# Feed-forward work spread over all four head pairs of a chunk, with the stores of finished chunks moved to match

A Trainium2 kernel in raw Bass, reviewed for correctness before it was run.

## The reference

~~~python
import numpy as np
import jax
import jax.numpy as jnp
def _softmax(x, axis=-1):
    return jax.nn.softmax(x, axis=axis)
def _gelu(x):
    return jax.nn.gelu(x, approximate=True)
def _silu(x):
    return jax.nn.silu(x)
def _sigmoid(x):
    return jax.nn.sigmoid(x)
def _layernorm(x, axis=-1, eps=1e-05):
    m = jnp.mean(x, axis=axis, keepdims=True)
    v = jnp.var(x, axis=axis, keepdims=True)
    return (x - m) / jnp.sqrt(v + eps)
def _scatter_add(tgt, idx, src, axis=0):
    return tgt.at[idx].add(src)
def _segment_sum(src, seg, n):
    return jax.ops.segment_sum(src, seg, n)
kernel_name = 'mk_seq_preln_d1_jaxref_r4_6cd3c4'
def setup_inputs(seed: int=0):
    np.random.seed(seed)
    _w = jnp.asarray
    def _L0_attn_setup():
        import jax, jax.numpy as jnp
        import numpy as np
        D_MODEL = 512
        N_QUERY = 4
        N_HEAD = 8
        D_HEAD = D_MODEL // (N_QUERY * N_HEAD)
        D_KV = D_HEAD * N_HEAD
        BATCH, SEQ = (2, 512)
        key = jax.random.key(seed)
        ks = jax.random.split(key, 5)
        w_scale = 1.0 / np.sqrt(D_MODEL).astype(np.float32)
        x = jax.random.normal(ks[0], (BATCH, SEQ, D_MODEL), jnp.float32)
        Wq = jax.random.normal(ks[1], (D_MODEL, D_MODEL), jnp.float32) * w_scale
        Wk = jax.random.normal(ks[2], (D_KV, D_MODEL), jnp.float32) * w_scale
        Wv = jax.random.normal(ks[3], (D_KV, D_MODEL), jnp.float32) * w_scale
        memory = jax.random.normal(ks[4], (D_KV, D_KV), jnp.float32) * 0.02
        memory_norm = jnp.ones((D_KV, 1), jnp.float32)
        memory_weight = jnp.ones((1,), jnp.float32)
        return dict(x=x, Wq=Wq, Wk=Wk, Wv=Wv, memory=memory, memory_norm=memory_norm, memory_weight=memory_weight)
    _L0_attn_in = _L0_attn_setup()
    def _L0_ffn_setup():
        import jax, jax.numpy as jnp
        import numpy as np
        _FP8_DTYPE = jnp.float8_e4m3fn
        _FP8_MAX = 448.0
        key = jax.random.key(seed)
        k_x, k_w = jax.random.split(key)
        B, S, IN, OUT = (2, 2048, 512, 512)
        x = jax.random.normal(k_x, (B, S, IN), dtype=jnp.float32)
        w_f32 = jax.random.normal(k_w, (OUT, IN), dtype=jnp.float32) * 0.02
        weight = w_f32.astype(_FP8_DTYPE)
        weight_scale = jnp.asarray(1.5, dtype=jnp.float32)
        input_scale = jnp.asarray(0.75, dtype=jnp.bfloat16)
        return {'x': x, 'weight': weight, 'weight_scale': weight_scale, 'input_scale': input_scale}
    _L0_ffn_in = _L0_ffn_setup()
    _d = {'L0_attn_x': _L0_attn_in['x'], 'L0_attn_Wq': _L0_attn_in['Wq'], 'L0_attn_Wk': _L0_attn_in['Wk'], 'L0_attn_Wv': _L0_attn_in['Wv'], 'L0_attn_memory': _L0_attn_in['memory'], 'L0_attn_memory_norm': _L0_attn_in['memory_norm'], 'L0_attn_memory_weight': _L0_attn_in['memory_weight'], 'L0_ffn_weight': _L0_ffn_in['weight'], 'L0_ffn_weight_scale': _L0_ffn_in['weight_scale'], 'L0_ffn_input_scale': _L0_ffn_in['input_scale']}
    _x0 = _d['L0_attn_x']
    _d['L0_attn_x'] = jax.random.normal(jax.random.fold_in(jax.random.key(seed), 1), (2, 2048, 512), dtype=_x0.dtype)
    del _x0
    return _d
def reference(L0_attn_x, L0_attn_Wq, L0_attn_Wk, L0_attn_Wv, L0_attn_memory, L0_attn_memory_norm, L0_attn_memory_weight, L0_ffn_weight, L0_ffn_weight_scale, L0_ffn_input_scale):
    def _L0_attn_ref(x, Wq, Wk, Wv, memory, memory_norm, memory_weight):
        import jax, jax.numpy as jnp
        import numpy as np
        D_MODEL = 512
        N_QUERY = 4
        N_HEAD = 8
        D_HEAD = D_MODEL // (N_QUERY * N_HEAD)
        D_KV = D_HEAD * N_HEAD
        BATCH, SEQ = (2, 512)
        b, s, d = x.shape
        q = x @ Wq.T
        k = x @ Wk.T
        v = x @ Wv.T
        qh = q.reshape(b, s, N_QUERY, N_HEAD, D_HEAD)
        kh = k.reshape(b, s, N_HEAD, D_HEAD)
        vh = v.reshape(b, s, N_HEAD, D_HEAD)
        scale = np.float32(1.0 / np.sqrt(np.float32(D_HEAD)))
        scores = jnp.einsum('bsqhd,bthd->bqhst', qh, kh) * scale
        probs = jax.nn.softmax(scores, axis=-1)
        a_dot = jnp.einsum('bqhst,bthd->bsqhd', probs, vh)
        a_dot = a_dot.reshape(b, s, N_QUERY * N_HEAD, D_HEAD)
        sigma_q = jax.nn.elu(q.reshape(b, s, N_QUERY, D_KV))
        a_mem = sigma_q @ memory / (sigma_q @ memory_norm)
        a_mem = a_mem.reshape(b, s, N_QUERY * N_HEAD, D_HEAD)
        w = jax.nn.sigmoid(memory_weight)
        out = a_dot * (1.0 - w) + a_mem * w
        return out.reshape(b, s, D_MODEL)
    def _L0_ffn_ref(x, weight, weight_scale, input_scale):
        import jax, jax.numpy as jnp
        import numpy as np
        _FP8_DTYPE = jnp.float8_e4m3fn
        _FP8_MAX = 448.0
        orig_dtype = x.dtype
        w = weight.astype(orig_dtype) * weight_scale.astype(orig_dtype)
        s_f32 = input_scale.astype(jnp.float32)
        x_scaled = x.astype(jnp.float32) / s_f32
        x_fp8 = jnp.clip(x_scaled, -_FP8_MAX, _FP8_MAX).astype(_FP8_DTYPE)
        x_qdq = x_fp8.astype(orig_dtype) * s_f32.astype(orig_dtype)
        return jnp.einsum('bsi,oi->bso', x_qdq, w)
    x = L0_attn_x
    x = x + _L0_attn_ref(_layernorm(x, axis=-1), L0_attn_Wq, L0_attn_Wk, L0_attn_Wv, L0_attn_memory, L0_attn_memory_norm, L0_attn_memory_weight)
    x = x + _L0_ffn_ref(_layernorm(x, axis=-1), L0_ffn_weight, L0_ffn_weight_scale, L0_ffn_input_scale)
    return x
_drawn_inputs = setup_inputs
def setup_inputs(seed=0):
    import zlib
    import numpy as np
    out = dict(_drawn_inputs(seed))
    spreads = {'L0_attn_memory_norm': (1.0, 0.2)}
    factors = {'L0_attn_Wk': 2.805, 'L0_attn_Wv': 2.705}
    for name, (base, spread) in spreads.items():
        noise = np.random.default_rng([zlib.crc32(name.encode()), seed]).standard_normal(out[name].shape)
        drawn = base * np.exp(spread * noise) if base else spread * noise
        out[name] = jnp.asarray(drawn.astype(out[name].dtype))
    for name, factor in factors.items():
        out[name] = (out[name] * factor).astype(out[name].dtype)
    return out
~~~

## The kernel before

This version passed the check below.

Parts that the change does not touch are left out, as marked.

~~~python
from contextlib import ExitStack
import concourse.bass as bass
import numpy as np
from concourse import mybir
from concourse.alu_op_type import AluOpType as ALU
F32 = mybir.dt.float32
BF16 = mybir.dt.bfloat16
I32 = mybir.dt.int32
U8 = mybir.dt.uint8
ACT = mybir.ActivationFunctionType
AX = mybir.AxisListType
MAX_OVER_PARTITIONS = bass.bass_isa.ReduceOp.max
P = 128
BATCH, SEQ, DM = 2, 2048, 512
HEADS, QG, DH = 8, 4, 16
KV = HEADS * DH
CH = 512
CPB = SEQ // CH
NG = BATCH * CPB
TPC = CH // P
KT = DM // P
NT = NG * TPC
ST = SEQ // P
VW = 32
SPLIT = 3
Q_PART = (0, 0, 0, 1, 1, 2)
K_PART = (0, 1, 2, 0, 1, 0)
TERMS = len(Q_PART)
ROWS = TERMS * DH
AUG = ROWS + SPLIT
SCALE = DH ** -0.5
LN_EPS = 1e-5
FP8_MAX = 448.0
ONE_FREE, TWO_FREE, THREE_FREE = 1, 2, 3
STRIPS = QG * ST
UNIT = 2
UNITS = STRIPS // UNIT
UNITS_OF_TILE = QG // UNIT
SLOTS = 3
PSLOTS = 8
GUARD_MARGIN = 1.02
GUARD_LIMIT = 130.0 / (SCALE * GUARD_MARGIN)
GUARD_OFFSET = 3.0 / SCALE
FFN_AT = tuple(range(11, 11 + 4 * TPC, 2))
MEMORY_AT = 2
W_TURN_AT = UNITS - 4 * KT
FFN_AT = tuple(range(11, 11 + 4 * TPC, 2))
def units_since(u):
    return SLOTS if u >= SLOTS else u + UNITS - max(w for w in range(UNITS) if w % SLOTS == u)
def attention_ffn(nc, x, Wq, Wk, Wv, memory, memory_norm, memory_weight, weight, weight_scale, input_scale, out,
                  q_aug, k_aug, v_aug, guard):
    x_tiles = x.rearrange("(t p) d -> p t d", p=P)
    out_tiles = out.rearrange("(t p) d -> p t d", p=P)
    with ExitStack() as ctx:
        def sb(name, shape, dt):
            return ctx.enter_context(nc.sbuf_tensor(name, shape, dt))
        def sem(name):
            return ctx.enter_context(nc.semaphore(name))
        ps = ctx.enter_context(nc.psum_tensor("ps", [P, 8, 512], F32))
        resid = sb("resid", [P, NT, DM], F32)
        ident = sb("ident", [P, P], F32)
        ident_bf = sb("ident_bf", [P, P], BF16)
        head_ones = sb("head_ones", [P, P], BF16)
        minus_half = sb("minus_half", [P, TPC], F32)
        eps = sb("eps", [P, TPC], F32)
        half = sb("half", [P, 2 * BATCH], F32)
        k_sum = sb("k_sum", [P, NG], F32)
        k_total = sb("k_total", [P, BATCH], F32)
        k_mean_sq = sb("k_mean_sq", [P, BATCH], BF16)
        wT_ffn = sb("wT_ffn", [P, KT, DM], BF16)
        scalars = sb("scalars", [P, 10], F32)
        mem_w, e_neg, one_plus, w_mem, w_dot, ws_col, s_col, inv_s, sw = (scalars[:, i:i + 1] for i in range(9))
        s_raw = sb("s_raw", [P, 1], BF16)
        q_st = sb("q_st", [P, 2, QG * CH], BF16)
# ... lines 75 to 211 left out
        def _(sp):
# ... lines 213 to 225 left out
            def store_parts(c, it, last):
                for par in range(2):
# ... lines 228 to 230 left out
                    for o in range(QG + 1):
# ... lines 232 to 234 left out
                        for r in range(TERMS):
# ... lines 236 to 242 left out
                            sp.dma_start(dst, src).then_inc(parts_stored[o], 16)
                    sp.wait_ge(v_tile_ready, c + par + 1 + ONE_FREE)
                    sp.dma_start(v_dst(c + par), v_tiles[:, par, :, :, :].rearrange("p h t w -> p h (t w)"))\
                        .then_inc(v_stored[par], 16)
# ... lines 247 to 293 left out
            bound_too_wide = sp.value_load(wide[0:1, 0:1], min_val=0, max_val=1)
            with sp.If(bound_too_wide):
                for par in range(2):
                    sp.wait_ge(operands_loaded[par], 64)
                with sp.Fori(0, NG) as g:
                    for h in range(HEADS):
                        n = g * HEADS + h
                        sp.wait_ge(gm_stored, 16 * n + 16)
                        load_qk(n, g, h, 0, gm_loaded)
                        sp.wait_ge(gm_split, n + 1)
                        sp.dma_start(guard[bass.ds(n, 1), :, :].rearrange("a i (u p) -> u (a i) p", p=P),
                                     gm_parts[:, :, :]).then_inc(gm_stored, 16)
                sp.wait_ge(gm_stored, 16 * (NG * HEADS + 1))
                load_qk(0, 0, 0, 0, gm_loaded)
                for h in range(2):
                    load_guard(h, h, gm_loaded)
                sp.wait_ge(gm_loaded, 32 * (NG * HEADS + 2))
            def load_block(g, h):
                n = g * HEADS + h
                par = h % 2
                sp.wait_ge(pv_done, (n - 1) * ST)
                load_qk(n, g, h, par, operands_loaded[par])
                load_v(g, h, par)
                load_guard(n, par, operands_loaded[par])
            for h in range(2, HEADS):
                load_block(0, h)
            with sp.Fori(1, NG) as g:
                for h in range(HEADS // 2):
                    load_block(g, h)
                sp.wait_ge(y_ready, g * TPC + ONE_FREE)
                sp.dma_start(out_tiles[:, bass.ds((g - 1) * TPC, TPC), :], y_out[:, :, :]).then_inc(y_stored, 16)
                for h in range(HEADS // 2, HEADS):
                    load_block(g, h)
            for t in range(TPC):
                sp.wait_ge(y_ready, (NG - 1) * TPC + t + 1 + ONE_FREE)
                sp.dma_start(out_tiles[:, NT - TPC + t, :], y_out[:, t, :]).then_inc(y_stored, 16)
            sp.wait_ge(y_stored, 16 * (NG + TPC))
        @block.gpsimd
        def _(pool_e):
            pool_e.memset(ident[:, :], 0.0).then_inc(zeros_set, 1)
            pool_e.memset(ident_bf[:, :], 0.0).then_inc(zeros_set, 1)
            pool_e.memset(head_ones[:, :], 1.0).then_inc(zeros_set, 1)
            pool_e.wait_ge(zeros_set, 3)
            for m in (ident, ident_bf):
                pool_e.affine_select(out=m[:, :], in_=m[:, :], compare_op=ALU.not_equal, fill=1.0, base=0,
                                     pattern=[[-1, P]], channel_multiplier=1).then_inc(consts_set, 1)
            blocks = head_ones[:, :].rearrange("p (a b) -> p a b", b=DH)
            pool_e.affine_select(out=blocks, in_=blocks, compare_op=ALU.is_ge, fill=0.0, base=0,
                                 pattern=[[-DH, HEADS], [0, DH]], channel_multiplier=1).then_inc(zeros_set, 1)
            pool_e.wait_ge(zeros_set, 4)
            pool_e.affine_select(out=blocks, in_=blocks, compare_op=ALU.is_ge, fill=0.0, base=DH - 1,
                                 pattern=[[DH, HEADS], [0, DH]], channel_multiplier=-1).then_inc(consts_set, 1)
            pool_e.memset(minus_half[:, :], -0.5).then_inc(consts_set, 1)
            pool_e.memset(half[:, :], 0.5).then_inc(consts_set, 1)
# ... lines 348 to 356 left out
            def rstd_of(c, par):
                pool_e.wait_ge(moments_ready, c + 1)
                pool_e.tensor_tensor(var_eps[:, :], moments[:, par, :, 1], eps[:, :], ALU.add)\
                    .then_inc(eps_added, 1)
                pool_e.wait_ge(eps_added, c + 1)
                pool_e.tensor_tensor(rstd[:, par, :], var_eps[:, :], minus_half[:, :], ALU.pow).then_inc(rstd_ready, 1)
            def bound_roots(b):
                pool_e.wait_ge(bound_in, 2 * b + 2)
                pool_e.tensor_tensor(bound[:, 4:6, b:b + 1], bound[:, 2:4, b:b + 1], half[:, 0:2].unsqueeze(2), ALU.pow)\
                    .then_inc(bound_root, 1)
            def chunk(c, par, last, first_guard=False):
                for o in range(QG + 1):
                    if o == 2 and not last:
# ... lines 370 to 396 left out
            with pool_e.Fori(0, NG) as g:
                pool_e.wait_ge(f_moments, g + 1)
                pool_e.tensor_tensor(var_eps[:, :], moments[:, 0, :, 1], eps[:, :], ALU.add).then_inc(f_eps, 1)
                pool_e.wait_ge(f_eps, g + 1)
                pool_e.tensor_tensor(rstd[:, 0, :], var_eps[:, :], minus_half[:, :], ALU.pow).then_inc(f_rstd, 1)
                pool_e.wait_ge(f_rstd, g + 1)
        @block.scalar
        def _(act):
# ... lines 405 to 419 left out
            for j in range(3 * KT // 2):
# ... lines 421 to 426 left out
                act.activation(dst, src, ACT.Copy).then_inc(w_copied, 1)
            def copy_xnT(c, par, ks, first=False):
                if not first:
                    act.wait_ge(v_proj_ready, c)
# ... lines 431 to 433 left out
            def exp_neg(c, par, o):
                act.wait_ge(pj_read, c * QG + o + 1 + ONE_FREE)
                act.activation(epos[:, o % 2, :], neg[:, o % 2, :], ACT.Exp, scale=-1.0).then_inc(epos_ready, 1)
            def second_part(c, par, o):
                act.wait_ge(rest_ready, c * (QG + 1) + o + 1 + TWO_FREE)
                act.activation(parts[:, o, 1, :], r32[:, (par * (QG + 1) + o) % 2, :], ACT.Copy).then_inc(part2_ready, 1)
            def chunk(c, par, last):
# ... lines 441 to 455 left out
                second_part(c, par, QG)
                act.wait_ge(v_proj_ready, c + 1 + ONE_FREE)
                act.wait_ge(v_stored[par], (c - par) * 8 + 16)
                act.wait_ge(scal, 4)
# ... lines 460 to 469 left out
            with act.Fori(0, NG * HEADS // 2) as pair:
                for v in range(2 * UNITS):
                    act.wait_ge(scores_ready, pair * (2 * UNITS) + v + 1)
                    act.activation(probs[:, v % PSLOTS, :],
                                   sc[v % UNITS % SLOTS][:, :, :].rearrange("p a b -> p (a b)"), ACT.Exp,
                                   scale=SCALE).then_inc(probs_ready, 1)
            for t in range(TPC):
                act.wait_ge(xq_turned, (NG - 1) * TPC + t + 1)
                act.activation(last_xqT[:, t, :, :].rearrange("p k s -> p (k s)"), last_ffn_tp[t % 2], ACT.Copy)\
                    .then_inc(xqT_ready, 1)
        @block.tensor
        def _(pe):
# ... lines 482 to 505 left out
            def memory_products(c, q):
                pe.wait_ge(sigma_ready, c * QG + q + 1 + TWO_FREE)
                pe.wait_ge(am_used, c * QG + q + ONE_FREE)
                for t in range(TPC):
                    last = pe.matmul(am[:, t // 2, t % 2, :], sigma[:, q, t * P:t * P + P], mem_aug[:, :],
                                     start=True, stop=True)
                last.then_inc(am_ready, 1)
            def mean_key_norm(b):
                pe.wait_ge(k_mean_ready, b + 1)
                pe.matmul(k_norm[b], head_ones[:, :], k_mean_sq[:, b:b + 1], start=True, stop=True).then_inc(k_mean_norm, 1)
            def chunk(c, par, first_chunk=False, first_guard=False, last_chunk=False):
                for o in range(QG + 1):
                    if o == 1:
                        pe.wait_ge(p32_ready, c * (QG + 1) + TWO_FREE)
                    else:
                        pe.wait_ge(pj_read, c * QG + max(o - 1, 0) + ONE_FREE)
                    for k in range(KT):
                        if o == 0:
# ... lines 524 to 557 left out
            mean_key_norm(1)
            pe.wait_ge(am_used, (NG - 1) * QG + ONE_FREE)
            pe.wait_ge(v_tile_ready, NG + ONE_FREE)
            pe.wait_ge(wide_ready, 1)
            bound_too_wide = pe.value_load(wide[0:1, 0:1], min_val=0, max_val=1)
            with pe.If(bound_too_wide):
                with pe.Fori(0, NG * HEADS) as n:
                    pe.wait_ge(gm_loaded, n * 32 + 32)
                    for u in range(QG * TPC):
                        pe.wait_ge(gm_scores_used, n * (QG * TPC) + u + ONE_FREE)
                        for c4 in range(CPB):
                            last = pe.matmul(ps[:, c4, :], q_st[0:ROWS, 0, u * P:u * P + P],
                                             k_st[0:ROWS, 0, c4 * CH:c4 * CH + CH], start=True, stop=True)
                        last.then_inc(gm_scores, 1)
                    pe.wait_ge(gm_scores_used, n * (QG * TPC) + QG * TPC + ONE_FREE)
                    pe.transpose(ps[0:QG * TPC, 6, 0:P], row_max[:, :], ident[:, :]).then_inc(gm_turned, 1)
                pe.wait_ge(gm_loaded, 32 * (NG * HEADS + 2))
            def scores(n, par, u):
                pe.wait_ge(probs_ready, n * UNITS + u - units_since(u) + 1 + THREE_FREE)
                for x in range(UNIT):
                    j, q = divmod(UNIT * u + x, QG)
                    last = pe.matmul(sc[u % SLOTS][:, x, :], k_st[0:AUG, par, j * P:j * P + P],
                                     q_st[0:AUG, par, q * CH:q * CH + CH], start=True, stop=True)
                last.then_inc(scores_ready, 1)
            def weigh_v(n, par, u):
                if u % UNITS_OF_TILE == UNITS_OF_TILE - 1:
                    j = u // UNITS_OF_TILE
                    slot = (par * UNITS + UNITS_OF_TILE * j) % PSLOTS
                    by_place = probs[:, slot:slot + UNITS_OF_TILE, :]\
                        .rearrange("p u (q t c s) -> p c (u q t) s", q=UNIT, t=TPC, c=P // VW)
                    for c in range(P // VW):
                        last = pe.matmul(acc[par][VW * c:VW * c + VW, :].rearrange("v (i s) -> v i s", s=VW),
                                         v_st[:, par, j, :], by_place[:, c, :, :], start=(j == 0), stop=(j == ST - 1))
                    last.then_inc(pv_done, 1)
            def ffn_turn(g, t):
                if t == 0:
                    pe.wait_ge(xq_ready, g + 1)
                pe.wait_ge(y_ready, g * TPC + t + ONE_FREE)
                for k in range(KT):
                    last = pe.transpose(ffn_tp[:, k * P:k * P + P], xq[:, t, k * P:k * P + P], ident_bf[:, :])
                last.then_inc(xq_turned, 1)
            def ffn_product(g, t):
                pe.wait_ge(xqT_ready, g * TPC + t + 1)
                for k in range(KT):
                    last = pe.matmul(ffn_ps, xqT[:, k, :], wT_ffn[:, k, :], start=(k == 0), stop=(k == KT - 1))
                last.then_inc(ffn_ready, 1)
            def last_memory_products(i):
                q, half_q = divmod(i, 2)
                pe.wait_ge(sigma_ready, NG * QG + TWO_FREE)
                pe.wait_ge(am_used, (NG - 1) * QG + i + ONE_FREE)
                for t in range(2):
                    tokens = (2 * half_q + t) * P
                    last = pe.matmul(last_am[:, t, :], sigma[:, q, tokens:tokens + P], mem_aug[:, :], start=True, stop=True)
                last.then_inc(am_ready, 1)
            def turn_ffn_weight(k):
                if k == 0:
                    pe.wait_ge(dec, 8)
                    pe.wait_ge(acc_read, 1 + TWO_FREE)
                pe.wait_ge(wf_copied, k)
                for a in range(KT):
                    last = pe.transpose(ffn_tp[:, a * P:a * P + P], w_val[:, a, k * P:k * P + P], ident_bf[:, :])
                last.then_inc(wf_turned, 1)
            def pair(n0, trip, first=False, weight_read=False, ffn_g=None, ffn_read=None):
                for par in range(2):
                    n = n0 + par
                    pe.wait_ge(operands_loaded[par], trip * 64 + 64)
                    for u in range(UNITS):
                        if u == 0 and not (first and par == 0):
                            pe.wait_ge(probs_ready, n * UNITS - SLOTS + 1 + THREE_FREE)
                            weigh_v(n - 1, 1 - par, UNITS - SLOTS)
                        scores(n, par, u)
                        if u >= SLOTS:
                            if u == SLOTS:
                                pe.wait_ge(acc_read, n + 1)
                                if first and par == 1:
                                    pe.wait_ge(am_used, (NG + 1) * QG + ONE_FREE)
                                if weight_read and par == 0:
                                    pe.wait_ge(wf_copied, KT)
                                if ffn_read is not None and par == 0:
                                    pe.wait_ge(y_ready, ffn_read)
                            weigh_v(n, par, u - SLOTS)
                        elif u > 0 and not (first and par == 0):
                            weigh_v(n - 1, 1 - par, UNITS + u - SLOTS)
                        if first and par == 0:
                            if u % 2 == 0 and 0 <= u - MEMORY_AT < 4 * QG:
                                last_memory_products((u - MEMORY_AT) // 2)
                        if first and par == 1 and u >= W_TURN_AT and (u - W_TURN_AT) % 4 == 0:
                            turn_ffn_weight((u - W_TURN_AT) // 4)
                        if ffn_g is not None and par == 1 and u in FFN_AT:
                            step = FFN_AT.index(u)
                            if step == 0:
                                pe.wait_ge(acc_read, n + TWO_FREE)
                            (ffn_turn, ffn_product)[step % 2](ffn_g, step // 2)
            pairs = HEADS // 2
            pair(0, 0, first=True)
            with pe.Fori(1, pairs) as hp:
                pair(2 * hp, hp, weight_read=True)
            with pe.Fori(1, NG) as g:
                pair(g * HEADS, g * pairs, ffn_g=g - 1)
                with pe.Fori(1, pairs) as hp:
                    pair(g * HEADS + 2 * hp, g * pairs + hp, ffn_read=g * TPC + ONE_FREE)
            last_n = NG * HEADS - 1
            for u in range(UNITS - SLOTS, UNITS):
                pe.wait_ge(probs_ready, last_n * UNITS + u + 1 + THREE_FREE)
                weigh_v(last_n, 1, u)
            def last_ffn_turn(t):
                pe.wait_ge(xq_ready, NG + t)
                if t >= 2:
                    pe.wait_ge(xqT_ready, (NG - 1) * TPC + t - 1)
                for k in range(KT):
                    last = pe.transpose(last_ffn_tp[t % 2][:, k * P:k * P + P], xq[:, t, k * P:k * P + P], ident_bf[:, :])
                last.then_inc(xq_turned, 1)
            def last_ffn_product(t):
                pe.wait_ge(xqT_ready, (NG - 1) * TPC + t + 1)
                for k in range(KT):
                    last = pe.matmul(last_ffn[t], last_xqT[:, t, k, :], wT_ffn[:, k, :], start=(k == 0), stop=(k == KT - 1))
                last.then_inc(ffn_ready, 1)
            for t in range(0, TPC, 2):
                last_ffn_turn(t)
                last_ffn_turn(t + 1)
                last_ffn_product(t)
                last_ffn_product(t + 1)
        @block.vector
        def _(dve):
            dve.sem_inc(rest_ready, TWO_FREE)
            dve.sem_inc(sigma_ready, TWO_FREE)
            dve.sem_inc(am_used, ONE_FREE)
            dve.sem_inc(acc_read, TWO_FREE)
            dve.sem_inc(n2_used, ONE_FREE)
            dve.sem_inc(gm_scores_used, ONE_FREE)
            dve.sem_inc(y_ready, ONE_FREE)
            def statistics(c):
                for t in range(TPC):
# ... lines 691 to 708 left out
            dve.wait_ge(e_neg_ready, 1)
            dve.tensor_scalar(one_plus, e_neg, 1.0, None, ALU.add).then_inc(scal, 1)
            dve.wait_ge(scal, 1)
            dve.reciprocal(w_mem, one_plus).then_inc(scal, 1)
            dve.wait_ge(scal, 2)
            dve.tensor_scalar(w_dot, w_mem, -1.0, 1.0, ALU.mult, ALU.add).then_inc(scal, 1)
            dve.tensor_scalar(mem_aug[:, 0:KV], mem_aug[:, 0:KV], w_mem, None, ALU.mult).then_inc(scal, 1)
            dve.tensor_copy(s_col, s_raw[:, :]).then_inc(scal, 1)
            dve.wait_ge(scal, 5)
            dve.reciprocal(inv_s, s_col).then_inc(scal, 1)
            dve.tensor_tensor(sw, s_col, ws_col, ALU.mult).then_inc(scal, 1)
            def finish(c, par, o):
                i = c * (QG + 1) + o
# ... lines 722 to 725 left out
                if o < QG:
                    dve.wait_ge(epos_ready, c * QG + o + 1)
                    dve.scalar_tensor_tensor(sigma[:, o, :], epos[:, o % 2, :], -1.0, relu[:, o % 2, :],
                                             ALU.add, ALU.add).then_inc(sigma_ready, 1)
                dve.wait_ge(n2_ready, i + 1)
                dve.tensor_reduce(norm2[:, bass.ds(c, 1), o], n2, AX.X, ALU.max).then_inc(n2_used, 1)
            def memory_part(c, q):
                dve.wait_ge(am_ready, c * QG + q + 1)
# ... lines 734 to 740 left out
            GUARD_STEPS = 10
            def guard_sums(b):
                dve.wait_ge(n2_used, (b + 1) * CPB * (QG + 1) + ONE_FREE)
                chunks, step = slice(b * CPB, (b + 1) * CPB), b * GUARD_STEPS
                dve.tensor_reduce(k_total[:, b:b + 1], k_sum[:, chunks], AX.X, ALU.add).then_inc(gd, 1)
                dve.tensor_reduce(bound[:, 0, b:b + 1], norm2[:, chunks, 0:QG], AX.XY, ALU.max).then_inc(gd, 1)
                dve.tensor_reduce(bound[:, 1, b:b + 1], norm2[:, chunks, QG], AX.X, ALU.max).then_inc(gd, 1)
                dve.wait_ge(gd, step + 1)
                dve.scalar_tensor_tensor(k_mean_sq[:, b:b + 1], k_total[:, b:b + 1], 1.0 / SEQ ** 2, k_total[:, b:b + 1],
                                         ALU.mult, ALU.mult).then_inc(k_mean_ready, 1)
                dve.wait_ge(gd, step + 3)
                dve.tensor_tensor(bound[:, 2, b:b + 1], bound[:, 0, b:b + 1], bound[:, 1, b:b + 1], ALU.mult).then_inc(bound_in, 1)
            def guard_products(b):
                dve.wait_ge(k_mean_norm, b + 1)
                dve.tensor_tensor(bound[:, 3, b:b + 1], bound[:, 0, b:b + 1], k_norm[b], ALU.mult).then_inc(bound_in, 1)
            def guard_value(b):
                step = b * GUARD_STEPS + 3
                dve.wait_ge(bound_root, b + 1)
                dve.tensor_tensor(bound[:, 6, b:b + 1], bound[:, 4, b:b + 1], bound[:, 5, b:b + 1], ALU.add).then_inc(range_ready, 1)
                dve.tensor_tensor(bound[:, 7, b:b + 1], bound[:, 4, b:b + 1], bound[:, 5, b:b + 1], ALU.subtract).then_inc(gd, 1)
                dve.wait_ge(gd, step + 1)
                dve.tensor_scalar(bound[:, 8, b:b + 1], bound[:, 7, b:b + 1], -GUARD_MARGIN / 2, GUARD_OFFSET, ALU.mult, ALU.add)\
                    .then_inc(gd, 1)
                dve.wait_ge(gd, step + 2)
                dve.tensor_copy(guard_bf[:, b, 0:1], bound[:, 8, b:b + 1]).then_inc(gd, 1)
                dve.wait_ge(gd, step + 3)
                dve.tensor_tensor(guard_rest[:, b:b + 1], bound[:, 8, b:b + 1], guard_bf[:, b, 0:1], ALU.subtract).then_inc(gd, 1)
                dve.wait_ge(gd, step + 4)
                dve.tensor_copy(guard_bf[:, b, 1:2], guard_rest[:, b:b + 1]).then_inc(gd, 1)
                dve.wait_ge(gd, step + 5)
                dve.tensor_tensor(guard_bf[:, b, 2:3], guard_rest[:, b:b + 1], guard_bf[:, b, 1:2], ALU.subtract).then_inc(gd, 1)
                dve.wait_ge(gd, step + 6)
                dve.tensor_copy(guard_parts[:, b, :], guard_bf[:, b, :]).then_inc(gd, 1)
            def fill_guard_rows(b):
# ... lines 775 to 779 left out
                for i in range(SPLIT):
                    dve.tensor_scalar(guard_rows[:, i, :], ones_row[:, :], guard_parts[:, b, i:i + 1], None, ALU.mult)\
                        .then_inc(guard_rows_ready, 1)
            def chunk(c, par, first_chunk=False, first_guard=False, last_chunk=False):
                for o in range(QG + 1):
                    i = c * (QG + 1) + o
# ... lines 786 to 829 left out
            dve.wait_ge(gd, BATCH * GUARD_STEPS + 1)
            dve.tensor_scalar(wide[:, :], widest[:, :], GUARD_LIMIT, None, ALU.is_gt).then_inc(wide_ready, 1)
            fill_guard_rows(1)
            dve.wait_ge(wide_ready, 1)
            bound_too_wide = dve.value_load(wide[0:1, 0:1], min_val=0, max_val=1)
            with dve.If(bound_too_wide):
                with dve.Fori(0, NG * HEADS) as n:
# ... lines 837 to 840 left out
                    turned = ps[0:QG * TPC, 6, 0:P]
                    dve.tensor_scalar(gm_parts[:, 0, :], turned, -1.0, None, ALU.mult).then_inc(gm_step, 1)
                    dve.wait_ge(gm_step, n * 3 + 1)
                    dve.scalar_tensor_tensor(gm_rest[:, :], turned, -1.0, gm_parts[:, 0, :], ALU.mult, ALU.subtract)\
# ... lines 845 to 863 left out
            dve.wait_ge(dec, 1)
            dve.tensor_scalar(sign, mag, 128.0, 128.0, ALU.is_ge, ALU.mult).then_inc(dec, 1)
            dve.wait_ge(dec, 2)
            dve.tensor_tensor(mag, mag, sign, ALU.subtract).then_inc(dec, 1)
            dve.wait_ge(dec, 3)
            dve.tensor_scalar(mag.bitcast(I32), mag, 960.0, 2.0 ** 20, ALU.add, ALU.mult).then_inc(dec, 1)
            dve.wait_ge(dec, 4)
            dve.tensor_scalar(twice, mag, 2.0, -2.0 ** -6, ALU.mult, ALU.add).then_inc(dec, 1)
            dve.wait_ge(dec, 5)
            dve.tensor_tensor(mag, mag, twice, ALU.min).then_inc(dec, 1)
            dve.tensor_scalar(sign, sign, -2.0 / 128.0, 1.0, ALU.mult, ALU.add).then_inc(dec, 1)
            dve.wait_ge(dec, 7)
            dve.tensor_tensor(w_val[:, :, :], mag, sign, ALU.mult).then_inc(dec, 1)
            def copy_ffn_weight():
                for k in range(KT):
                    dve.wait_ge(wf_turned, k + 1)
                    dve.tensor_copy(wT_ffn[:, k, :], ffn_tp).then_inc(wf_copied, 1)
            def add_head(n, par, g, h):
                dve.wait_ge(pv_done, n * ST + ST)
                dve.transpose(by_token[:, :, :, :].rearrange("p q t v -> p (q t v)"), acc[par]).then_inc(acc_read, 1)
# ... lines 884 to 889 left out
                dve.wait_ge(head_out_ready, n + 1)
                cols = resid[:, bass.ds(g * TPC, TPC), :].rearrange("p t (q f) -> p q t f", q=QG)[:, :, :, bass.ds(h * DH, DH)]
                dve.tensor_tensor(cols, cols, head_out[:, :, :, :], ALU.add)
            def chunk_moments(g):
                dve.drain()
                for t in range(TPC):
                    dve.bn_stats(stats[:, t, :], resid[:, bass.ds(g * TPC + t, 1), :].rearrange("p a d -> p (a d)"))
                dve.drain()
                for t in range(TPC):
                    last = dve.bn_aggr(moments[:, 0, t, :], stats[:, t, :])
                last.then_inc(f_moments, 1)
                dve.wait_ge(f_rstd, g + 1)
                dve.tensor_scalar(rstd_s[:, :], rstd[:, 0, :], inv_s, None, ALU.mult).then_inc(f_step, 1)
                dve.wait_ge(f_step, g * 6 + 1)
            def round_to_float8(g):
                chunk_moments(g)
                xs, big = work[:, 0:4, :], work[:, 4:8, :]
                for t in range(TPC):
                    last = dve.tensor_scalar(work[:, t, :], resid[:, bass.ds(g * TPC + t, 1), :].rearrange("p a d -> p (a d)"),
                                             moments[:, 0, t, 0:1], rstd_s[:, t:t + 1], ALU.subtract, ALU.mult)
                last.then_inc(f_step, 1)
                dve.wait_ge(f_step, g * 6 + 2)
                dve.tensor_scalar(xs, xs, FP8_MAX, -FP8_MAX, ALU.min, ALU.max).then_inc(f_step, 1)
                dve.wait_ge(f_step, g * 6 + 3)
                dve.tensor_scalar(big.bitcast(I32), xs.bitcast(I32), 0x7F800000, None, ALU.bitwise_and).then_inc(f_step, 1)
                dve.wait_ge(f_step, g * 6 + 4)
                dve.tensor_scalar(big, big, 2.0 ** -6, 1.5 * 2.0 ** 20, ALU.max, ALU.mult).then_inc(f_step, 1)
                dve.wait_ge(f_step, g * 6 + 5)
                dve.tensor_tensor(xs, xs, big, ALU.add).then_inc(f_step, 1)
                dve.wait_ge(f_step, g * 6 + 6)
                dve.tensor_tensor(xq, xs, big, ALU.subtract).then_inc(xq_ready, 1)
            def ffn_out(g):
                for t in range(TPC):
                    dve.wait_ge(xq_turned, g * TPC + t + 1)
                    dve.tensor_copy(xqT[:, :, :].rearrange("p k s -> p (k s)"), ffn_tp).then_inc(xqT_ready, 1)
                    dve.wait_ge(ffn_ready, g * TPC + t + 1)
                    if t == 0:
                        dve.wait_ge(y_stored, g * 16 + 16)
                    dve.scalar_tensor_tensor(y_out[:, t, :], ffn_ps, sw,
                                             resid[:, bass.ds(g * TPC + t, 1), :].rearrange("p a d -> p (a d)"),
                                             ALU.mult, ALU.add).then_inc(y_ready, 1)
            def round_last_chunk(t0):
                g = NG - 1
                for stage in range(6):
                    for t in (t0, t0 + 1):
                        done = 5 * t0 + 2 * stage + t - t0
                        if stage > 0:
                            dve.wait_ge(last_step, done - 1)
                        x_s, big = work[:, t, :], work[:, 4 + t, :]
                        if stage == 0:
                            op = dve.tensor_scalar(x_s, resid[:, g * TPC + t, :], moments[:, 0, t, 0:1], rstd_s[:, t:t + 1],
                                                   ALU.subtract, ALU.mult)
                        elif stage == 1:
                            op = dve.tensor_scalar(x_s, x_s, FP8_MAX, -FP8_MAX, ALU.min, ALU.max)
                        elif stage == 2:
                            op = dve.tensor_scalar(big.bitcast(I32), x_s.bitcast(I32), 0x7F800000, None, ALU.bitwise_and)
                        elif stage == 3:
                            op = dve.tensor_scalar(big, big, 2.0 ** -6, 1.5 * 2.0 ** 20, ALU.max, ALU.mult)
                        elif stage == 4:
                            op = dve.tensor_tensor(x_s, x_s, big, ALU.add)
                        else:
                            op = dve.tensor_tensor(xq[:, t, :], x_s, big, ALU.subtract)
                        op.then_inc(xq_ready if stage == 5 else last_step, 1)
            add_head(0, 0, 0, 0)
            copy_ffn_weight()
            add_head(1, 1, 0, 1)
            with dve.Fori(1, HEADS // 2) as hp:
                for par in range(2):
                    add_head(2 * hp + par, par, 0, 2 * hp + par)
            with dve.Fori(1, NG) as g:
                round_to_float8(g - 1)
                add_head(g * HEADS, 0, g, 0)
                ffn_out(g - 1)
                add_head(g * HEADS + 1, 1, g, 1)
                with dve.Fori(1, HEADS // 2) as hp:
                    for par in range(2):
                        add_head(g * HEADS + 2 * hp + par, par, g, 2 * hp + par)
            chunk_moments(NG - 1)
            for t in range(0, TPC, 2):
                round_last_chunk(t)
            for t in range(TPC):
                dve.wait_ge(ffn_ready, (NG - 1) * TPC + t + 1)
                if t == 0:
                    dve.wait_ge(y_stored, 16 * NG)
                dve.scalar_tensor_tensor(y_out[:, t, :], last_ffn[t], sw, resid[:, NT - TPC + t, :], ALU.mult, ALU.add)\
                    .then_inc(y_ready, 1)
def kernel(L0_attn_x, L0_attn_Wq, L0_attn_Wk, L0_attn_Wv, L0_attn_memory, L0_attn_memory_norm, L0_attn_memory_weight,
           L0_ffn_weight, L0_ffn_weight_scale, L0_ffn_input_scale):
    import concourse.bacc as bacc
    from concourse.bass_utils import run_bass_kernel_spmd
    nc = bacc.Bacc("TRN2", target_bir_lowering=False, num_devices=1)
    inputs = {
        "x": np.ascontiguousarray(L0_attn_x).reshape(BATCH * SEQ, DM),
        "Wq": np.ascontiguousarray(L0_attn_Wq),
        "Wk": np.ascontiguousarray(L0_attn_Wk),
        "Wv": np.ascontiguousarray(L0_attn_Wv),
        "memory": np.ascontiguousarray(L0_attn_memory),
        "memory_norm": np.ascontiguousarray(L0_attn_memory_norm),
# ... lines 988 to 992 left out
    aps = [nc.dram_tensor(f"in_{name}", a.shape, mybir.dt.from_np(a.dtype), kind="ExternalInput").ap()
           for name, a in inputs.items()]
    out = nc.dram_tensor("out", (BATCH * SEQ, DM), F32, kind="ExternalOutput").ap()
    q_aug = nc.dram_tensor("q_aug", (NG * HEADS, ROWS, QG * CH), BF16, kind="Internal").ap()
    k_aug = nc.dram_tensor("k_aug", (NG * HEADS, ROWS, CH), BF16, kind="Internal").ap()
    v_aug = nc.dram_tensor("v_aug", (NG, HEADS, P, TPC * VW), F32, kind="Internal").ap()
    guard = nc.dram_tensor("guard", (NG * HEADS, SPLIT, QG * CH), BF16, kind="Internal").ap()
# ... lines 1000 to 1003 left out
~~~

## The change

The feed-forward part of chunk g-1 used to run inside the first head pair of chunk g, all four token tiles in a row, which stalled attention there. The change gives one token tile to each of the four pairs. Its transposes go at one unit, and the four products of its accumulation go at separate units between the score and value matmuls. The vector engine finishes one tile per pair, and the sync engine stores a finished chunk early in the following chunk.

~~~diff
--- before.py
+++ after.py
@@ -40,12 +40,12 @@
 PSLOTS = 8
 GUARD_MARGIN = 1.02
 GUARD_LIMIT = 130.0 / (SCALE * GUARD_MARGIN)
 GUARD_OFFSET = 3.0 / SCALE
-FFN_AT = tuple(range(11, 11 + 4 * TPC, 2))
+FFN_TURN_AT = 11
+FFN_PRODUCT_AT = tuple(range(15, 15 + 3 * KT, 3))
 MEMORY_AT = 2
 W_TURN_AT = UNITS - 4 * KT
-FFN_AT = tuple(range(11, 11 + 4 * TPC, 2))
 def units_since(u):
     return SLOTS if u >= SLOTS else u + UNITS - max(w for w in range(UNITS) if w % SLOTS == u)
 def attention_ffn(nc, x, Wq, Wk, Wv, memory, memory_norm, memory_weight, weight, weight_scale, input_scale, out,
                   q_aug, k_aug, v_aug, guard):
@@ -316,15 +316,19 @@
                 load_v(g, h, par)
                 load_guard(n, par, operands_loaded[par])
             for h in range(2, HEADS):
                 load_block(0, h)
-            with sp.Fori(1, NG) as g:
-                for h in range(HEADS // 2):
+            def store_chunk(g):
+                sp.wait_ge(y_ready, (g + 1) * TPC + ONE_FREE)
+                sp.dma_start(out_tiles[:, bass.ds(g * TPC, TPC), :], y_out[:, :, :]).then_inc(y_stored, 16)
+            for h in range(HEADS):
+                load_block(1, h)
+            with sp.Fori(2, NG) as g:
+                for h in range(HEADS):
+                    if h == 2:
+                        store_chunk(g - 2)
                     load_block(g, h)
-                sp.wait_ge(y_ready, g * TPC + ONE_FREE)
-                sp.dma_start(out_tiles[:, bass.ds((g - 1) * TPC, TPC), :], y_out[:, :, :]).then_inc(y_stored, 16)
-                for h in range(HEADS // 2, HEADS):
-                    load_block(g, h)
+            store_chunk(NG - 2)
             for t in range(TPC):
                 sp.wait_ge(y_ready, (NG - 1) * TPC + t + 1 + ONE_FREE)
                 sp.dma_start(out_tiles[:, NT - TPC + t, :], y_out[:, t, :]).then_inc(y_stored, 16)
             sp.wait_ge(y_stored, 16 * (NG + TPC))
@@ -589,19 +593,20 @@
                         last = pe.matmul(acc[par][VW * c:VW * c + VW, :].rearrange("v (i s) -> v i s", s=VW),
                                          v_st[:, par, j, :], by_place[:, c, :, :], start=(j == 0), stop=(j == ST - 1))
                     last.then_inc(pv_done, 1)
             def ffn_turn(g, t):
-                if t == 0:
-                    pe.wait_ge(xq_ready, g + 1)
+                pe.wait_ge(xq_ready, g + 1)
                 pe.wait_ge(y_ready, g * TPC + t + ONE_FREE)
                 for k in range(KT):
-                    last = pe.transpose(ffn_tp[:, k * P:k * P + P], xq[:, t, k * P:k * P + P], ident_bf[:, :])
+                    last = pe.transpose(ffn_tp[:, k * P:k * P + P],
+                                        xq[:, bass.ds(t, 1), k * P:k * P + P].rearrange("p a d -> p (a d)"), ident_bf[:, :])
                 last.then_inc(xq_turned, 1)
-            def ffn_product(g, t):
-                pe.wait_ge(xqT_ready, g * TPC + t + 1)
-                for k in range(KT):
-                    last = pe.matmul(ffn_ps, xqT[:, k, :], wT_ffn[:, k, :], start=(k == 0), stop=(k == KT - 1))
-                last.then_inc(ffn_ready, 1)
+            def ffn_product(g, t, k):
+                if k == 0:
+                    pe.wait_ge(xqT_ready, g * TPC + t + 1)
+                last = pe.matmul(ffn_ps, xqT[:, k, :], wT_ffn[:, k, :], start=(k == 0), stop=(k == KT - 1))
+                if k == KT - 1:
+                    last.then_inc(ffn_ready, 1)
             def last_memory_products(i):
                 q, half_q = divmod(i, 2)
                 pe.wait_ge(sigma_ready, NG * QG + TWO_FREE)
                 pe.wait_ge(am_used, (NG - 1) * QG + i + ONE_FREE)
@@ -616,9 +621,9 @@
                 pe.wait_ge(wf_copied, k)
                 for a in range(KT):
                     last = pe.transpose(ffn_tp[:, a * P:a * P + P], w_val[:, a, k * P:k * P + P], ident_bf[:, :])
                 last.then_inc(wf_turned, 1)
-            def pair(n0, trip, first=False, weight_read=False, ffn_g=None, ffn_read=None):
+            def pair(n0, trip, first=False, weight_read=False, ffn=None):
                 for par in range(2):
                     n = n0 + par
                     pe.wait_ge(operands_loaded[par], trip * 64 + 64)
                     for u in range(UNITS):
@@ -632,31 +637,32 @@
                                 if first and par == 1:
                                     pe.wait_ge(am_used, (NG + 1) * QG + ONE_FREE)
                                 if weight_read and par == 0:
                                     pe.wait_ge(wf_copied, KT)
-                                if ffn_read is not None and par == 0:
-                                    pe.wait_ge(y_ready, ffn_read)
+                                if ffn is not None and par == 0:
+                                    g, t = ffn
+                                    pe.wait_ge(y_ready, g * TPC + t + ONE_FREE)
                             weigh_v(n, par, u - SLOTS)
                         elif u > 0 and not (first and par == 0):
                             weigh_v(n - 1, 1 - par, UNITS + u - SLOTS)
                         if first and par == 0:
                             if u % 2 == 0 and 0 <= u - MEMORY_AT < 4 * QG:
                                 last_memory_products((u - MEMORY_AT) // 2)
                         if first and par == 1 and u >= W_TURN_AT and (u - W_TURN_AT) % 4 == 0:
                             turn_ffn_weight((u - W_TURN_AT) // 4)
-                        if ffn_g is not None and par == 1 and u in FFN_AT:
-                            step = FFN_AT.index(u)
-                            if step == 0:
+                        if ffn is not None and par == 1:
+                            if u == FFN_TURN_AT:
                                 pe.wait_ge(acc_read, n + TWO_FREE)
-                            (ffn_turn, ffn_product)[step % 2](ffn_g, step // 2)
+                                ffn_turn(*ffn)
+                            if u in FFN_PRODUCT_AT:
+                                ffn_product(*ffn, FFN_PRODUCT_AT.index(u))
             pairs = HEADS // 2
             pair(0, 0, first=True)
             with pe.Fori(1, pairs) as hp:
                 pair(2 * hp, hp, weight_read=True)
             with pe.Fori(1, NG) as g:
-                pair(g * HEADS, g * pairs, ffn_g=g - 1)
-                with pe.Fori(1, pairs) as hp:
-                    pair(g * HEADS + 2 * hp, g * pairs + hp, ffn_read=g * TPC + ONE_FREE)
+                with pe.Fori(0, pairs) as hp:
+                    pair(g * HEADS + 2 * hp, g * pairs + hp, ffn=(g - 1, hp))
             last_n = NG * HEADS - 1
             for u in range(UNITS - SLOTS, UNITS):
                 pe.wait_ge(probs_ready, last_n * UNITS + u + 1 + THREE_FREE)
                 weigh_v(last_n, 1, u)
@@ -917,18 +923,16 @@
                 dve.wait_ge(f_step, g * 6 + 5)
                 dve.tensor_tensor(xs, xs, big, ALU.add).then_inc(f_step, 1)
                 dve.wait_ge(f_step, g * 6 + 6)
                 dve.tensor_tensor(xq, xs, big, ALU.subtract).then_inc(xq_ready, 1)
-            def ffn_out(g):
-                for t in range(TPC):
-                    dve.wait_ge(xq_turned, g * TPC + t + 1)
-                    dve.tensor_copy(xqT[:, :, :].rearrange("p k s -> p (k s)"), ffn_tp).then_inc(xqT_ready, 1)
-                    dve.wait_ge(ffn_ready, g * TPC + t + 1)
-                    if t == 0:
-                        dve.wait_ge(y_stored, g * 16 + 16)
-                    dve.scalar_tensor_tensor(y_out[:, t, :], ffn_ps, sw,
-                                             resid[:, bass.ds(g * TPC + t, 1), :].rearrange("p a d -> p (a d)"),
-                                             ALU.mult, ALU.add).then_inc(y_ready, 1)
+            def ffn_out(g, t):
+                dve.wait_ge(xq_turned, g * TPC + t + 1)
+                dve.tensor_copy(xqT[:, :, :].rearrange("p k s -> p (k s)"), ffn_tp).then_inc(xqT_ready, 1)
+                dve.wait_ge(ffn_ready, g * TPC + t + 1)
+                dve.wait_ge(y_stored, g * 16 + 16)
+                dve.scalar_tensor_tensor(y_out[:, bass.ds(t, 1), :].rearrange("p a d -> p (a d)"), ffn_ps, sw,
+                                         resid[:, bass.ds(g * TPC + t, 1), :].rearrange("p a d -> p (a d)"),
+                                         ALU.mult, ALU.add).then_inc(y_ready, 1)
             def round_last_chunk(t0):
                 g = NG - 1
                 for stage in range(6):
                     for t in (t0, t0 + 1):
@@ -957,14 +961,12 @@
                 for par in range(2):
                     add_head(2 * hp + par, par, 0, 2 * hp + par)
             with dve.Fori(1, NG) as g:
                 round_to_float8(g - 1)
-                add_head(g * HEADS, 0, g, 0)
-                ffn_out(g - 1)
-                add_head(g * HEADS + 1, 1, g, 1)
-                with dve.Fori(1, HEADS // 2) as hp:
-                    for par in range(2):
-                        add_head(g * HEADS + 2 * hp + par, par, g, 2 * hp + par)
+                with dve.Fori(0, HEADS // 2) as hp:
+                    add_head(g * HEADS + 2 * hp, 0, g, 2 * hp)
+                    ffn_out(g - 1, hp)
+                    add_head(g * HEADS + 2 * hp + 1, 1, g, 2 * hp + 1)
             chunk_moments(NG - 1)
             for t in range(0, TPC, 2):
                 round_last_chunk(t)
             for t in range(TPC):
~~~

## The check

The check is the build for the chip, then a run in the instruction-level simulator with its race detector on. The run must end, and the outputs must be finite and agree with the reference within bounds. The ways it can end:

A. it passes
B. a data race: two accesses to the same memory (SBUF, PSUM or DRAM) that nothing orders, a PSUM bank conflict among them
C. a semaphore race: a wait that different increments can meet, or an increment or clear that is not ordered with a wait and can change what the wait sees
D. deadlock or hang: instructions wait on each other for ever, whether the build finds the cycle, the simulator stops, or the run times out
E. NaN or inf turns up in an output or on the way
F. wrong values: finite, but they differ from the reference by more than the check allows
G. a read of memory that was never written or still holds another tile's data, or an access out of bounds
H. the build refuses the kernel: no space, an operand or instruction that the hardware rules do not allow, or a check of the builder such as low-precision accumulation
I. the chip stops the program with an error

## The review, before the run

**PSUM bank shared by `acc[0]`, `ffn_tp` and `ffn_ps`.** This is the main risk. The definitions are not shown, but the waits place the feed-forward views in head parity 0's bank.
- The turn at u=11 of par 1 waits `acc_read >= n + TWO_FREE`. With two initial increments, that means head n-1, the last user of `acc[0]`, has been read.
- The product at u=15 waits `xqT_ready`, so the DVE copy out of `ffn_tp` has ended.
- DVE reads `ffn_ps` after `ffn_ready`, which the k=3 matmul at u=24 raises.
- The next pair writes `acc[0]` first at par 0, u=3, after `pe.wait_ge(y_ready, g * TPC + t + ONE_FREE)`. That value means every earlier tile has been read. For g=1, hp=0 it is 1, the initial value.

**Open accumulation group.** The products run at u = 15, 18, 21 and 24. The matmuls between them write the score banks and `acc[1]`. The `weigh_v(n - 1, 1 - par, ...)` calls that touch `acc[0]` during par 1 occur only at u=0..2. The Trainium skill's PSUM page says a starting matmul clears flags only in its own bank and quadrants, so the partial sum survives.

**`xq`.** It now lives through four pairs. The next write is in the next `round_to_float8`, by which time DVE has waited `xq_turned` for t=3. The old order already kept `xq` live across an `add_head`, and that code uses the same scratch for each head.

**`xqT`.** It is rewritten after the next `xq_turned`. DVE has already waited `ffn_ready` for the previous tile, so the split products have finished reading.

**`y_out` and `y_stored`.**
- The final wait, 16*(8+4)=192, implies an initial 16 plus 11 stores. The new SP code makes six stores in `Fori(2, NG)`, one `store_chunk(NG - 2)` and four tile stores, which is 11.
- `ffn_out(g, t)` waits 16g+16, meaning all stores before chunk g have landed.
- The last phase waits 128 = 16+7*16.
- Two chunk stores cannot be in flight together, since the later one needs `y_ready` increments that follow the earlier one's `y_stored`.

**`y_ready`.** `store_chunk(g)` waits 4(g+1)+1, which covers all four tiles of chunk g. The tail waits 28+t+2, as before.

**Deadlock.** For chunk f, DVE's first `ffn_out` runs in head 8(f+1)+1 and needs the store of chunk f-1. SP issues that store after `load_block(f+1, 1)`, which needs only head 8(f+1)-1 finished. The last tile of chunk f-1 was produced in that head or just after it. Operands for heads 8(f+1) and 8(f+1)+1 are requested before the store, so PE is not starved. Between u=11 and u=24, PE needs DVE only for the `xqT` copy, and DVE is already in `ffn_out`. `add_head(n0+1)` comes later, but PE at u=3 of the next head needs only n0 to have been read.

**Tail.** The last `ffn_ps` use moved to the last pair. `last_ffn_turn` waits `xq_ready >= NG + t`. The loop gives 7 increments, so this needs `round_last_chunk`, which follows every `ffn_out` in DVE order. `xqT_ready` passes from DVE to ACT at 28, ordered through `xq_turned`.

**Loads.** `load_block(1, h)` with a Python g follows the form of `load_block(0, h)`. Head order, and trip = `g * pairs + hp`, are unchanged.

**Indices.** `bass.ds(t, 1)` ranges over 0..3 of 4. The `resid` tile index ranges over 0..27, and the store start over 0..24. `FFN_AT` and `ffn_read` have no remaining users in the visible code.

**Numerics.** Per tile, the operands and k order are the same.

**Least trusted place.** It is the new dynamic slice on PE, `xq[:, bass.ds(t, 1), k * P:k * P + P].rearrange("p a d -> p (a d)")`. It merges a size-1 dimension of step 512 with a run of 128, which is contiguous only because the count is 1. The existing DVE uses in the code shown merge full rows. A builder that checks steps without exempting count 1 would refuse it. Hidden aliasing of `y_out` with `work` is the other gap, because the store can now overlap rounding. The old tail, though, also wrote `work` with no `y_stored` wait.

Chances: A 81, B 5, C 1, D 3, E 1, F 2, G 1, H 5, I 1.

Forecast: A

## The result

The version passed the check.

## Which parts matter

Each of these was run through the same check:

- the change without its part at lines 320 to 603 (from `with sp.Fori(1, NG) as g:`) of the kernel before: was refused by the build ("ValueError: Cannot take boolean of RuntimeValue at compile time! Try & or | instead /   line 480, in attention_ffn: @block.tensor /   line 659, in _: pair(g * HEADS + 2 * hp, g * pairs + hp, ffn=(g - 1, hp))")
- the change without its part at lines 921 to 966 (from `def ffn_out(g):`) of the kernel before: deadlocked ("DeadlockException: Deadlock detected! / simulate(): machine quiescent with 12 timeline(s) still parked — deadlock: /   core 0 I-1320: parked on SemWait { wait: SyncWait { sync_type: semaphore, id: 171, ant_name: Some("f_moments"), wait_mode: sem_ge_reg, wait_value: None, wait_reg: Some("Pool_tmp_1317") }, receive_overhead_ns: 35 }")

## Why

The change does one thing in three streams. It binds token tile `hp` of chunk g-1 to head pair `hp` of chunk g, and it moves the store past the last pair. It holds because PE, DVE and SP all moved together.

**Order on PE and DVE.** DVE now runs `add_head(n0)`, `ffn_out(g - 1, hp)`, `add_head(n0+1)` in each pair from chunk 1 on.
- In par 1 of the same pair, PE waits at u=3 for `acc_read >= n + 1` and at u=11 for `acc_read >= n + TWO_FREE`.
- With two initial increments, the second wait needs head n0 read. `add_head(n0)` stands before `ffn_out`, so it is met.
- Neither wait needs head n0+1, whose read stands after `ffn_out`.

The run that kept the old DVE part shows what happens otherwise; the following is counted out for g=1.
- DVE reads head 8, finishes tile 0, and then in `ffn_out(0)` waits for `xq_turned >= 2`.
- PE issues that turn in pair hp=1, par 1 (n=11), u=11.
- Earlier in PE's order, at n=11, u=3, it waits for `acc_read >= 12`, which needs head 9.
- `add_head(9)` stands after `ffn_out(0)` in DVE's code, so each waits for the other.

The run deadlocked. The one timeline printed is Pool on `f_moments`, which in the code shown only DVE's `chunk_moments` raises. The PE and DVE part of the cycle is therefore derived from the code, not printed.

**Runtime tile index.** `t` is now a loop register. The run without the part at lines 320 to 603 was refused with "Cannot take boolean of RuntimeValue at compile time!", raised under the call of `pair` with the loop register `hp`. The old `if t == 0:` in `ffn_turn` fits that error. The new code waits unconditionally instead: `xq_ready >= g + 1` on PE and `y_stored >= g * 16 + 16` on DVE. Both hold for every tile of a chunk, so repeating them costs no correctness. The builder accepted `xq[:, bass.ds(t, 1), ...]` on PE.

**PSUM.** The three `sc` slots of two banks and the two `acc` banks appear to fill all eight, so `ffn_tp` and `ffn_ps` must share one; the waits point to `acc[0]`.
- The turn (u=11) and products (u=15, 18, 21, 24) all lie in par 1. There `acc[0]` takes value products only at u=0..2, so no other matmul touches the open group.
- The next write to `acc[0]` follows `pe.wait_ge(y_ready, g * TPC + t + ONE_FREE)` in the next pair, which requires the previous tile to have been read.
- A fixed wait such as the old `ffn_read`, true for the whole trip, could not say this for each tile. Dropping the `t` term would let head sums overwrite an unread product (not run).

**Store.** `store_chunk(g - 2)` stands before `load_block(g, 2)`. The last tile of chunk g-2 is computed in the last pair of chunk g-1, whose operands were all requested earlier.
- Left in the middle of chunk g, SP would wait for tile 3 before requesting heads 4 to 7. PE needs heads 6 and 7 to produce that tile, so this would be a deadlock. It was not run: the part holding it also held the line the build refused.
- Counts: six stores in the loop, one after it and four tiles make 11. With the initial 16 that the first DVE wait implies, this meets 192. The DVE tail's 128 is 16 + 7·16.

**Not settled.** The bank assignment is inferred. No run isolates the `y_ready` wait, the product positions or the store position. No run shows whether the stall that the change targets became smaller.

## On a chip

The pass gives no time on a chip, so whether spreading the tiles removes a stall is open; nothing shown measures it. The split accumulation relies on the `has_written` bits staying set while matmuls go to other banks. The Trainium skill's PSUM page supports that with trn2 measurements, but this kernel itself is not shown running on a chip.

## The review in hindsight

The forecast was right, and the deciding step was the deadlock trace. "PE at u=3 of the next head needs only n0 to have been read" holds for PE in both runs; what the run with the old DVE order lacks is `add_head(n0+1)` ahead of DVE's wait for the next tile's turn, and that run deadlocked. The store count of 11, with the waits at 128 and 192, also holds.

One detail is loose. The review says the next pair writes `acc[0]` first "at par 0, u=3". The call there is `weigh_v(n, par, 0)`, which issues nothing, because `u % UNITS_OF_TILE == UNITS_OF_TILE - 1` is false for 0. The first matmul comes at u=4. The `y_ready` wait stands at u=3, so the conclusion is unchanged.

The place trusted least, the dynamic slice of `xq` on PE, was accepted by the build. The review did not discuss why `if t == 0` had to go. That condition was the nearest build hazard: `t` became a loop register, and the run that kept the old helpers was refused for taking the boolean of a runtime value.

## What to carry to other kernels

When work is spread from one place in a loop over several trips, place every engine's wait and its release in code order again. Leaving the vector engine's half in its old order deadlocked here, although that half had been sound with its old partners. Look also for Python conditions on an index that has become a loop register: the build refused such a version here. Where the condition guards a wait, check whether the wait may stand unconditionally in every trip. In a deadlock report, the timeline printed may be a bystander, so derive the cycle from the code.
